# A change to a kernel

A Trainium2 kernel in raw Bass. Each change is traced through the code before it is run; then its result is given, and at the end why.

## The inputs

From the reference program:

~~~python
kernel_name = 'mk_xattn_ffn_d1_seqx_r8_71bc03'
~~~

The reference program's inputs, by name, type and shape:

~~~text
x: float32 [16, 128, 128]
ctx_1024: float32 [16, 128, 128]
L0_xattn_Wq: float32 [8, 64]
L0_xattn_bq: float32 [64]
L0_xattn_Wk: float32 [8, 64]
L0_xattn_bk: float32 [64]
L0_xattn_Wv: float32 [8, 64]
L0_xattn_bv: float32 [64]
L0_xattn_Wo: float32 [1024, 128]
L0_xattn_bo: float32 [128]
L0_ffn_router_w: float32 [128, 8]
L0_ffn_wv: float32 [8, 128, 512]
L0_ffn_sv: float32 [8, 1, 512]
L0_ffn_w: float32 [8, 128, 512]
L0_ffn_s: float32 [8, 1, 512]
L0_ffn_w1: float32 [8, 512, 128]
L0_ffn_s1: float32 [8, 1, 128]
~~~

## The kernel

This version passes the check below. Parts that the changes do not touch are left out, as marked.

~~~python
from contextlib import ExitStack
import concourse.bass as bass
from concourse import mybir
ALU = mybir.AluOpType
ACT = mybir.ActivationFunctionType
AX_X = mybir.AxisListType.X
F32 = mybir.dt.float32
I32 = mybir.dt.int32
P = 128
NT = 16
G = 4
NG = NT // G
H = 16
HD = 8
DK = 64
QW = (HD + 1) * H
E = 8
F = 512
FC = F // P
TOP = 2
ROWW = P + 2
TOKENS = NT * P
REGION = TOKENS + P
TILES = (TOP * TOKENS + E * (P - 1)) // P
SPARE = TOP * G
assert SPARE >= TILES - TOP * TOKENS // P
ROWS = E * REGION + SPARE * P
NOWHERE = 1 << 20
XB = 6
EPS = 1e-5
SCALE = DK ** -0.5
def xattn_moe_kernel(nc, x, ctx, Wq, bq, Wk, bk, Wv, bv, Wo, bo, router_w, wv, sv, w, s, w1, s1, out):
    stack = ExitStack()
    with stack:
        def sb(name, shape, dt=F32):
            return stack.enter_context(nc.sbuf_tensor(name, shape, dt))
        def sem(name):
            return stack.enter_context(nc.semaphore(name))
        bank = [stack.enter_context(nc.psum_tensor(f"bank{i}", [P, 512], F32)) for i in range(8)]
        routed = nc.dram_tensor("routed", [ROWS, ROWW], F32, kind="Internal").ap()
        expert_out = nc.dram_tensor("expert_out", [TOP * TOKENS, P], F32, kind="Internal").ap()
        ident = sb("ident", [P, P])
        ones = sb("ones", [P, P])
        before = sb("before", [P, P])
# ... lines 45 to 47 left out
        pause_dve, pause_act = sb("pause_dve", [P, 1]), sb("pause_act", [P, 1])
# ... lines 49 to 61 left out
        bv_rep = sb("bv_rep", [P, P])
        wv_diag = sb("wv_diag", [P, HD * (P + H)])
        wo_sb = sb("wo_sb", [P, HD, P])
# ... lines 65 to 69 left out
        router = sb("router", [P, E])
# ... lines 71 to 74 left out
        x2 = sb("x2", [P, NT, P])
# ... lines 76 to 83 left out
        qk = sb("qk", [P, 2, HD, H * H])
        neg_max = sb("neg_max", [P, 2, H])
        shifted = sb("shifted", [P, 2, H, H])
        probs = sb("probs", [P, 2, H, H])
        rowsum = sb("rowsum", [P, 2, H])
        rowinv = sb("rowinv", [P, 2, H])
        pv = sb("pv", [P, 2, H * HD, H])
        z0 = sb("z0", [P, 2, P])
        z = sb("z", [P, 2, P])
        zT = sb("zT", [P, 2, P])
        stats2 = sb("stats2", [P, G, 6])
        mv2 = sb("mv2", [P, G, 2])
        vtmp2 = sb("vtmp2", [P, G])
        rstd2 = sb("rstd2", [P, G])
        shift2 = sb("shift2", [P, G])
        rows = sb("rows", [P, G, TOP, ROWW])
        dest = sb("dest", [P, NT, TOP])
        gates = sb("gates", [P, TOP, G])
        rows_i = rows[:, :, :, :].bitcast(I32)
        xn2 = sb("xn2", [P, G, P])
        xn2T = sb("xn2T", [P, G, P])
        r1 = sb("r1", [P, G])
        r2 = sb("r2", [P, G, E])
        r3 = sb("r3", [P, G, E])
# ... lines 108 to 132 left out
        w1_sb = sb("w1_sb", [P, E * F])
        sv_rows = sb("sv_rows", [E * FC, P])
        sv_col = sb("sv_col", [P, E * FC])
# ... lines 136 to 142 left out
        hidT = x_flat[:, 0:2 * F].rearrange("p (b n) -> p b n", b=2)
        yo = x_flat[:, 2 * F:2 * F + XB * P].rearrange("p (b n) -> p b n", b=XB)
        xs_i = xs[:, :, :].bitcast(I32)
        got = pv[:, :, :, :].rearrange("p a (q m) g -> p (a q) (m g)", q=2)
        fin = qk[:, :, :, :].rearrange("p a (q i) s -> p (a q) (i s)", q=2)
        ld_small, ld_wo, ld_bo, ld_router, ld_sv = (sem(n) for n in (
            "ld_small", "ld_wo", "ld_bo", "ld_router", "ld_sv"))
        ld_x = [sem(f"ld_x{g}") for g in range(NG)]
        ld_ctx = [sem(f"ld_ctx{g}") for g in range(NG)]
        ld_wv, ld_wg, ld_gs, ld_w1, ld_s1 = (sem(n) for n in ("ld_wv", "ld_wg", "ld_gs", "ld_w1", "ld_s1"))
        pool_set = sem("pool_set")
        setup_pe, setup_dve, setup_step = sem("setup_pe"), sem("setup_dve"), sem("setup_step")
# ... lines 155 to 157 left out
        bias_ready, xb_ready, ctx_turned = sem("bias_ready"), sem("xb_ready"), sem("ctx_turned")
        xn_ready, xnT_psum, xnT_ready = sem("xn_ready"), sem("xnT_psum"), sem("xnT_ready")
        q_psum, q_ready, qk_ready = sem("q_psum"), sem("q_ready"), sem("qk_ready")
        s_psum, max_ready, s_shifted = sem("s_psum"), sem("max_ready"), sem("s_shifted")
        p_ready, sum_ready, inv_ready = sem("p_ready"), sem("sum_ready"), sem("inv_ready")
        pv_ready, z0_ready, z_ready = sem("pv_ready"), sem("z0_ready"), sem("z_ready")
        zT_psum, zT_ready, o_psum, x2_ready = (sem(n) for n in ("zT_psum", "zT_ready", "o_psum", "x2_ready"))
        sv_ready = sem("sv_ready")
        st2_ready, w1_scaled, g_scaled = sem("st2_ready"), sem("w1_scaled"), sem("g_scaled")
        mv2_ready, eps2_ready, rstd2_ready, shift2_ready = (
            sem(n) for n in ("mv2_ready", "eps2_ready", "rstd2_ready", "shift2_ready"))
        xn2_ready, carry_ready, meta_ready = sem("xn2_ready"), sem("carry_ready"), sem("meta_ready")
        rows_ready, xn2T_psum, xn2T_ready, logits_psum = (
            sem(n) for n in ("rows_ready", "xn2T_psum", "xn2T_ready", "logits_psum"))
        logits_shifted, logits_exp, picked_ready, rank_psum, pos_ready = (
            sem(n) for n in ("logits_shifted", "logits_exp", "picked_ready", "rank_psum", "pos_ready"))
        route_step = sem("route_step")
        scattered = sem("scattered")
# ... lines 176 to 186 left out
        POOL_SET = 16
        AHEAD = 2
        NORM, LOGITS, PLACES = 7, 8, 9
        SENDS = {9: 2, 10: 2, 11: 2, 12: 2}
        assert sum(SENDS.values()) == G * TOP
        def tile_at(g, j, lag):
            t = g * G + (AHEAD + j - lag)
            if isinstance(t, int) and not 0 <= t < NT:
                return None
            return t, (AHEAD + j - lag) % 2
        def group_at(g, j, lag):
            if (AHEAD + j - lag) % G:
                return None
            n = g + (AHEAD + j - lag) // G
            return None if isinstance(n, int) and not 0 <= n < NG else (n,)
        def second_on(t):
            return not isinstance(t, int) or t >= 2
        def first_on(t):
            return not isinstance(t, int) or t >= 1
        def attention_steps(eng, step):
            for g in (-1, 0):
                for j in range(G):
                    step(g, j)
            with eng.Fori(1, NG - 1) as g:
                for j in range(G):
                    step(g, j)
            for g in (NG - 1, NG):
                for j in range(G):
                    step(g, j)
        SENT = 16 * G * TOP
        full = (TILES - 3) // XB
        assert TILES - 3 == full * XB
        def ffn_steps(eng, step):
            for k in range(-3, XB):
                step(0, k)
            with eng.Fori(1, full) as i:
                for k in range(XB):
                    step(i, k)
            for k in range(3):
                step(full, k)
        def ffn_tile(i, k, ahead):
            c = 1 + k + ahead
            if isinstance(i, int) and not 0 <= i * XB + c < TILES:
                return None
            return i * XB + c, c, i
        def uses(i, c):
            return i + (c // XB + 1)
        with nc.Block() as block:
            @block.sync
            def _(sp):
# ... lines 237 to 256 left out
                def load(i, c):
                    if not (isinstance(i, int) and i == 0):
                        sp.wait_ge(y_sent[c], 16 * i)
                    r0 = sp.value_load(row_off[0:1, bass.ds(i * XB + c, 1)], min_val=0, max_val=ROWS - P)
                    sp.dma_start(xs[:, c, :], routed[bass.ds(r0, P), :]).then_inc(xs_loaded[c], 16)
# ... lines 262 to 269 left out
                for b in range(XB):
                    sp.wait_ge(y_sent[b], 16 * len(range(b, TILES, XB)))
                pairs = expert_out.rearrange("(t p k) d -> p t (k d)", p=P, k=TOP)
                for g in range(NG):
                    sp.dma_start(got[:, g, :].rearrange("p (t n) -> p t n", t=G),
                                 pairs[:, G * g:G * g + G, :]).then_inc(got_rows[g], 16)
                for g in range(NG):
                    sp.wait_ge(fin_ready, g + 1)
                    sp.dma_start(out.rearrange("t p d -> p t d")[:, G * g:G * g + G, :],
                                 x2[:, G * g:G * g + G, :]).then_inc(stored, 16)
                sp.wait_ge(stored, 16 * NG)
            @block.gpsimd
# ... lines 282 to 284 left out
                def built(ins):
                    steps[0] += 1
                    ins.then_inc(pool_set, 1)
                    pool.wait_ge(pool_set, steps[0])
# ... lines 289 to 315 left out
                def spare_tile(n):
                    r0 = E * REGION + n * P
                    pool.dma_start(routed[r0:r0 + P, :], pad_rows[:, :]).then_inc(scattered, 16)
# ... lines 319 to 324 left out
                def step(g, j):
                    if a := group_at(g, j, NORM):
                        n, = a
                        pool.wait_ge(mv2_ready, n * G + G)
                        pool.tensor_tensor(vtmp2[:, :], mv2[:, :, 1], eps[:, 0:G], ALU.add).then_inc(eps2_ready, 1)
                        pool.wait_ge(eps2_ready, n + 1)
                        pool.tensor_tensor(rstd2[:, :], vtmp2[:, :], minus_half[:, 0:G], ALU.pow).then_inc(rstd2_ready, 1)
                    if a := tile_at(g, j, 1):
                        t, b = a
                        if isinstance(t, int) and t == 0:
                            pool.wait_ge(bias_ready, 1)
                            pool.tensor_tensor(xb[:, :, :], x_sb[:, :, :],
                                               out_bias[:, :].unsqueeze(1).to_broadcast([P, NT, P]),
                                               ALU.add).then_inc(xb_ready, 1)
                            pool.wait_ge(ctx_turned, NG)
                        pool.wait_ge(p_ready, t + 1)
                        if second_on(t):
                            pool.wait_ge(z0_ready, t - 1)
                        pool.tensor_tensor(
                            pv[:, b, :, :].rearrange("p (h i) g -> p h i g", h=H),
                            probs[:, b, :, :].unsqueeze(2).to_broadcast([P, H, HD, H]),
                            ctx_ig[:, t, :, :].unsqueeze(1).to_broadcast([P, H, HD, H]), ALU.mult).then_inc(pv_ready, 1)
                    if isinstance(g, int) and g <= 0:
                        spare_tile((g + 1) * G + j)
                    sent = 0
                    for lag, many in SENDS.items():
                        if a := group_at(g, j, lag):
                            n, = a
                            if sent == 0:
                                pool.wait_ge(rows_ready, (n + 2) * TOP)
                                pool.wait_ge(meta_ready, (n + 1) * 2)
                                pool.wait_ge(pos_ready, n + 2)
                            for m in range(sent, sent + many):
                                pool.indirect_dma_start(
                                    out=routed[:, :],
                                    out_offset=bass.IndirectOffsetOnAxis(ap=pos[:, m // TOP, m % TOP:m % TOP + 1], axis=0),
                                    in_=rows[:, m // TOP, m % TOP, :], in_offset=None,
                                    bounds_check=last_row).then_inc(scattered, 16)
                        sent += many
# ... lines 364 to 373 left out
            def _(act):
# ... lines 375 to 386 left out
                def turn(g):
                    at = slice(g * G, g * G + G)
                    act.wait_ge(ld_ctx[g], 16)
                    nc.scalar.copy(ctx_ig[:, at, :, :],
                                   ctx_sb[:, at, :].rearrange("p t (h i) -> p t i h", h=H)).then_inc(ctx_turned, 1)
                turn(0)
                def step(g, j):
# ... lines 394 to 415 left out
                    if a := tile_at(g, j, 1):
                        t, b = a
                        act.wait_ge(s_shifted, t + 1)
                        if second_on(t):
                            act.wait_ge(pv_ready, t - 1)
                            act.wait_ge(sum_ready, t - 1)
                        nc.scalar.activation(probs[:, b, :, :], shifted[:, b, :, :], ACT.Exp).then_inc(p_ready, 1)
                    if a := group_at(g, j, LOGITS):
                        n, = a
                        act.wait_ge(logits_shifted, n + 1)
                        nc.scalar.activation(r3[:, :, :], r2[:, :, :], ACT.Exp).then_inc(logits_exp, 1)
                    if a := tile_at(g, j, 4):
# ... lines 428 to 431 left out
                        for c in range(2):
                            chunk = w1_sb[:, bass.ds((t * 2 + c) * P, P)]
                            nc.scalar.activation(chunk, chunk, ACT.Copy, scale=sv_col[:, bass.ds(t * 2 + c, 1)]).then_inc(w1_scaled, 1)
                    if a := tile_at(g, j, 2):
                        t, b = a
                        act.wait_ge(zT_psum, t + 1)
                        if second_on(t):
                            act.wait_ge(o_psum, t - 1)
                        nc.scalar.copy(zT[:, b, :], bank[4][:, 0:P]).then_inc(zT_ready, 1)
                    if a := tile_at(g, j, 2):
                        t, b = a
                        act.wait_ge(o_psum, t + 1)
                        nc.scalar.copy(x2[:, t, :], bank[5][:, 0:P]).then_inc(x2_ready, 1)
                    if a := group_at(g, j, PLACES):
                        n, = a
                        act.wait_ge(xn2_ready, n * G + G)
                        act.wait_ge(scattered, (n + 1) * SENT)
                        for k in range(TOP):
                            nc.scalar.copy(rows[:, :, k, 0:P], xn2[:, :, :]).then_inc(rows_ready, 1)
                    if a := group_at(g, j, NORM):
                        n, = a
                        act.wait_ge(shift2_ready, n + 1)
                        act.wait_ge(rows_ready, (n + 1) * TOP)
                        act.wait_ge(xn2T_psum, n + 1)
                        for m in range(G):
                            t = n * G + m
                            nc.scalar.activation(xn2[:, m, :], x2[:, t, :], ACT.Identity, scale=rstd2[:, m:m + 1],
                                                 bias=shift2[:, m:m + 1]).then_inc(xn2_ready, 1)
                        act.wait_ge(xn2T_psum, n + 2)
                        act.wait_ge(logits_psum, n + 1)
                        nc.scalar.copy(xn2T[:, :, :].rearrange("p t n -> p (t n)"), bank[6][:, :]).then_inc(xn2T_ready, 1)
                attention_steps(act, step)
                nc.scalar.activation(pause_act[:, :], eps[:, 0:1], ACT.Gelu_apprx_tanh)
                act.wait_ge(table_ready, 1)
# ... lines 466 to 490 left out
            def _(pe):
# ... lines 492 to 496 left out
                nc.tensor.transpose(bank[0][0:DK, 16:17 + HD], k9[:, :], ident[0:HD + 1, 0:HD + 1])
                nc.tensor.transpose(bank[0][:, 32:33 + HD], v9[:, :], ident[0:HD + 1, 0:HD + 1]).then_inc(setup_pe, 1)
                pe.wait_ge(setup_dve, 1)
                nc.tensor.matmul(bank[1][:, 0:HD + 1], qT_rep[:, :, :].rearrange("p h i -> p (h i)"), kT[:, :],
                                 start=True, stop=True)
                nc.tensor.matmul(bank[1][:, 16:17 + HD], bq_rep[:, :], kT[:, :], start=True, stop=True).then_inc(setup_pe, 1)
                pe.wait_ge(setup_dve, 4)
                def output_projection():
                    pe.wait_ge(ld_sv, 16)
                    nc.tensor.transpose(bank[6][:, 0:E * FC], sv_rows[:, :], ident[0:E * FC, 0:E * FC])
                    pe.wait_ge(ld_wo, 16)
                    for c in range(HD):
                        nc.tensor.matmul(bank[4][:, 0:P], wv_diag[:, c * P:c * P + P], wo_sb[:, c, :],
                                         start=(c == 0), stop=(c == HD - 1))
                    for c in range(HD):
                        mm = nc.tensor.matmul(bank[5][:, 0:P], bv_rep[:, :], wo_sb[:, c, :],
                                              start=(c == 0), stop=(c == HD - 1))
                    mm.then_inc(setup_pe, 1)
                def step(g, j):
                    if a := tile_at(g, j, -1):
                        t, b = a
# ... lines 518 to 524 left out
                    if a := tile_at(g, j, -2):
                        t, b = a
                        pe.wait_ge(xn_ready, t + 1)
                        if first_on(t):
                            pe.wait_ge(xnT_ready, t)
                        nc.tensor.transpose(bank[0][:, 0:P], xn[:, b, :], ident[:, :]).then_inc(xnT_psum, 1)
                    if isinstance(g, int) and (g, j) == (-1, 1):
                        output_projection()
                    if a := group_at(g, j, LOGITS):
                        n, = a
                        pe.wait_ge(xn2T_ready, n + 2)
                        pe.wait_ge(pos_ready, n + 1)
                        for m in range(G):
                            mm = nc.tensor.matmul(bank[7][:, m * E:m * E + E], xn2T[:, m, :], router[:, :],
                                                  start=True, stop=True)
                        mm.then_inc(logits_psum, 1)
                    if a := tile_at(g, j, 0):
                        t, b = a
                        pe.wait_ge(qk_ready, t + 1)
# ... lines 544 to 547 left out
                        for i in range(HD):
                            mm = nc.tensor.matmul(bank[2 + b][:, 0:H * H], ident[:, :], qk[:, b, i, :],
                                                  start=False, stop=(i == HD - 1))
                        mm.then_inc(s_psum, 1)
                    if a := group_at(g, j, PLACES):
                        n, = a
                        pe.wait_ge(picked_ready, n + 1)
                        rank = bank[7][:, 64:64 + G * E]
                        flat = picked[:, :, :].rearrange("p t e -> p (t e)")
# ... lines 557 to 569 left out
                    if a := tile_at(g, j, 2):
# ... lines 571 to 574 left out
                        if first_on(t):
                            pe.wait_ge(x2_ready, t)
                        nc.tensor.matmul(bank[5][:, 0:P], zT[:, b, :], o_proj[:, :], start=True, stop=False)
                        nc.tensor.matmul(bank[5][:, 0:P], ident[:, :], xb[:, t, :], start=False, stop=True).then_inc(o_psum, 1)
                    if a := group_at(g, j, NORM):
                        n, = a
                        pe.wait_ge(xn2T_ready, n + 1)
                        for m in range(G):
                            pe.wait_ge(xn2_ready, n * G + (m + 1))
                            mm = nc.tensor.transpose(bank[6][:, m * P:m * P + P], xn2[:, m, :], ident[:, :])
                        mm.then_inc(xn2T_psum, 1)
                pe.wait_ge(ld_router, 16)
                attention_steps(pe, step)
                pe.wait_ge(carry_ready, NG)
                nc.tensor.matmul(bank[6][:, 0:E], ones[:, :], carry[:, :], start=True, stop=True).then_inc(counts_psum, 1)
                pe.wait_ge(table_ready, 1)
                pe.wait_ge(w1_scaled, E * FC)
# ... lines 592 to 631 left out
            def _(dve):
                v = nc.vector
                chain = [0]
                def small(ins):
                    chain[0] += 1
                    ins.then_inc(setup_step, 1)
                    dve.wait_ge(setup_step, chain[0])
# ... lines 639 to 653 left out
                def statistics(g):
                    dve.wait_ge(ld_x[g], 16)
                    for t in range(g * G, g * G + G):
                        v.bn_stats(stats[:, t, :], x_sb[:, t, :]).then_inc(ln1_stats, 1)
                    for t in range(g * G, g * G + G):
                        dve.wait_ge(ln1_stats, t + 1)
                        v.bn_aggr(mv[:, t, :], stats[:, t, :]).then_inc(ln1_mv, 1)
                def shifts(g):
                    at = slice(g * G, g * G + G)
                    dve.wait_ge(ln1_rstd, g + 1)
                    dve.wait_ge(ln1_mv, g * G + G)
                    v.scalar_tensor_tensor(shift[:, at], mv[:, at, 0], -1.0, rstd[:, at], ALU.mult, ALU.mult).then_inc(ln1_shift, 1)
# ... lines 666 to 678 left out
                def output_projection():
                    dve.wait_ge(setup_pe, 3)
                    dve.wait_ge(ld_bo, 16)
                    v.tensor_tensor(out_bias[:, :], bank[5][:, 0:P], bo_b[:, :], ALU.add).then_inc(bias_ready, 1)
                    v.tensor_copy(o_proj[:, :], bank[4][:, 0:P]).then_inc(setup_dve, 1)
                    v.tensor_copy(sv_col[:, :], bank[6][:, 0:E * FC]).then_inc(sv_ready, 1)
                CHAIN = 21
                def step(g, j):
                    done = [0]
                    def routed_step(n, ins):
                        done[0] += 1
                        ins.then_inc(route_step, 1)
                        dve.wait_ge(route_step, n * CHAIN + done[0])
                    def wide(x):
                        return x.unsqueeze(2).to_broadcast([P, G, E])
                    if a := tile_at(g, j, 0):
                        t, b = a
                        if isinstance(t, int) and t < G:
                            dve.wait_ge(ctx_turned, min(t * G + 1, NG))
                        dve.wait_ge(q_ready, t + 1)
                        if second_on(t):
                            dve.wait_ge(s_psum, t - 1)
                        v.tensor_tensor(qk[:, b, :, :].rearrange("p i (h g) -> p i h g", h=H),
                                        q_sb[:, b, 0:HD, :].unsqueeze(3).to_broadcast([P, HD, H, H]),
                                        ctx_ig[:, t, :, :].unsqueeze(2).to_broadcast([P, HD, H, H]),
                                        ALU.mult).then_inc(qk_ready, 1)
                        if isinstance(t, int) and t == 0:
                            output_projection()
                    if a := tile_at(g, j, 1):
                        t, b = a
                        dve.wait_ge(s_psum, t + 1)
                        scores = bank[2 + b][:, 0:H * H].rearrange("p (h g) -> p h g", h=H)
                        v.tensor_reduce(neg_max[:, b, :], scores, AX_X, ALU.max, negate=True).then_inc(max_ready, 1)
                        dve.wait_ge(max_ready, t + 1)
                        if second_on(t):
                            dve.wait_ge(p_ready, t - 1)
                        v.tensor_tensor(shifted[:, b, :, :], scores,
                                        neg_max[:, b, :].unsqueeze(2).to_broadcast([P, H, H]), ALU.add).then_inc(s_shifted, 1)
                    def best_expert(n, k):
                        gate = gates[:, k, :]
                        routed_step(n, v.tensor_reduce(gate, route_p[:, :, :], AX_X, ALU.max))
                        routed_step(n, v.tensor_tensor(eq[:, :, :], route_p[:, :, :], wide(gate), ALU.is_equal))
                        routed_step(n, v.tensor_tensor(eq[:, :, :], eq[:, :, :], rev[:, :, :], ALU.mult))
                        routed_step(n, v.tensor_reduce(best[:, :], eq[:, :, :], AX_X, ALU.max))
                        routed_step(n, v.tensor_tensor(pick[:, k, :, :], rev[:, :, :], wide(best[:, :]), ALU.is_equal))
                    if a := group_at(g, j, LOGITS):
                        n, = a
                        dve.wait_ge(logits_psum, n + 2)
                        logits = bank[7][:, 0:G * E].rearrange("p (t e) -> p t e", t=G)
                        routed_step(n, v.tensor_reduce(r1[:, :], logits, AX_X, ALU.max, negate=True))
                        v.tensor_tensor(r2[:, :, :], logits, wide(r1[:, :]), ALU.add).then_inc(logits_shifted, 1)
                    if a := group_at(g, j, PLACES):
                        n, = a
# ... lines 732 to 734 left out
                        best_expert(n, 1)
                        v.tensor_tensor(picked[:, :, :], pick[:, 0, :, :], pick[:, 1, :, :], ALU.add).then_inc(picked_ready, 1)
                    if a := tile_at(g, j, 2):
                        t, b = a
                        dve.wait_ge(pv_ready, t + 1)
                        v.tensor_reduce(z0[:, b, :], pv[:, b, :, :], AX_X, ALU.add).then_inc(z0_ready, 1)
                    if a := tile_at(g, j, 1):
                        t, b = a
                        dve.wait_ge(p_ready, t + 1)
                        v.tensor_reduce(rowsum[:, b, :], probs[:, b, :, :], AX_X, ALU.add).then_inc(sum_ready, 1)
                        dve.wait_ge(sum_ready, t + 1)
                        v.reciprocal(rowinv[:, b, :], rowsum[:, b, :]).then_inc(inv_ready, 1)
                    if a := tile_at(g, j, 2):
                        t, b = a
                        dve.wait_ge(z0_ready, t + 1)
                        dve.wait_ge(inv_ready, t + 1)
                        if second_on(t):
                            dve.wait_ge(zT_psum, t - 1)
                        v.tensor_tensor(z[:, b, :].rearrange("p (h i) -> p h i", h=H),
                                        z0[:, b, :].rearrange("p (h i) -> p h i", h=H),
                                        rowinv[:, b, :].unsqueeze(2).to_broadcast([P, H, HD]), ALU.mult).then_inc(z_ready, 1)
                    if a := group_at(g, j, NORM):
                        n, = a
                        dve.wait_ge(rstd2_ready, n + 1)
                        v.scalar_tensor_tensor(shift2[:, :], mv2[:, :, 0], -1.0, rstd2[:, :],
                                               ALU.mult, ALU.mult).then_inc(shift2_ready, 1)
                    if a := tile_at(g, j, 3):
                        t, b = a
                        dve.wait_ge(x2_ready, t + 1)
                        m = (AHEAD + j - 3) % G
                        v.bn_stats(stats2[:, m, :], x2[:, t, :]).then_inc(st2_ready, 1)
                        dve.wait_ge(st2_ready, t + 1)
                        v.memset(pause_dve[:, :], 0.0)
                        v.bn_aggr(mv2[:, m, :], stats2[:, m, :]).then_inc(mv2_ready, 1)
                    if a := group_at(g, j, LOGITS):
                        n, = a
                        done[0] = 1
# ... lines 772 to 776 left out
                    if a := group_at(g, j, PLACES):
                        n, = a
                        done[0] = 15
                        dve.wait_ge(rank_psum, n + 1)
                        dve.wait_ge(scattered, (n + 1) * SENT)
                        v.tensor_copy(rows_i[:, :, :, P], dest[:, bass.ds(n * G, G), :]).then_inc(meta_ready, 1)
                        v.tensor_copy(rows[:, :, :, P + 1].rearrange("p t k -> p k t"), gates[:, :, :]).then_inc(meta_ready, 1)
                        rank = bank[7][:, 64:64 + G * E].rearrange("p (t e) -> p t e", t=G)
                        routed_step(n, v.tensor_tensor(slot[:, :, :], rank, region0[:, :, :], ALU.add))
                        for k in range(TOP):
# ... lines 787 to 795 left out
                def table(ins):
                    tab[0] += 1
                    ins.then_inc(table_step, 1)
                    dve.wait_ge(table_step, tab[0])
# ... lines 800 to 820 left out
                def ffn(i, k):
# ... lines 822 to 829 left out
                    if a := ffn_tile(i, k, -1):
# ... lines 831 to 833 left out
                        v.scalar_tensor_tensor(yo[:, c % XB, :], bank[6][:, 0:P], xs[:, c % XB, P + 1:P + 2],
                                               s1_sb[:, bass.ds(off, P)], ALU.mult, ALU.mult).then_inc(yo_ready, 1)
                ffn_steps(dve, ffn)
                for g in range(NG):
                    dve.wait_ge(got_rows[g], 16)
                    two = got[:, g, :].rearrange("p (t k d) -> p t k d", t=G, k=TOP)
                    part = fin[:, g, 0:G * P].rearrange("p (t d) -> p t d", t=G)
                    v.tensor_tensor(part, two[:, :, 0, :], two[:, :, 1, :], ALU.add).then_inc(pair_sum, 1)
                    dve.wait_ge(pair_sum, g + 1)
                    at = x2[:, G * g:G * g + G, :]
                    v.tensor_tensor(at, at, part, ALU.add).then_inc(fin_ready, 1)
_INS = ['x', 'ctx_1024', 'L0_xattn_Wq', 'L0_xattn_bq', 'L0_xattn_Wk', 'L0_xattn_bk', 'L0_xattn_Wv', 'L0_xattn_bv',
        'L0_xattn_Wo', 'L0_xattn_bo', 'L0_ffn_router_w', 'L0_ffn_wv', 'L0_ffn_sv', 'L0_ffn_w', 'L0_ffn_s',
        'L0_ffn_w1', 'L0_ffn_s1']
_OUTS = [((16, 128, 128), 'float32')]
def kernel(**inputs):
# ... lines 850 to 855 left out
    for name in _INS:
        a = _np.ascontiguousarray(inputs[name])
        arrays[f"in_{name}_dram"] = a
        args.append(nc.dram_tensor(f"in_{name}_dram", a.shape, _mybir.dt.from_np(a.dtype), kind="ExternalInput").ap())
    for i, (shape, dtype) in enumerate(_OUTS):
        dt = _mybir.dt.from_np(_np.dtype(dtype))
        args.append(nc.dram_tensor(f"out_{i}_dram", shape, dt, kind="ExternalOutput").ap())
    xattn_moe_kernel(nc, *args)
    r = _run(nc, [arrays], core_ids=[0])
    got = tuple(r.results[0][f"out_{i}_dram"] for i in range(len(_OUTS)))
    return got[0]
~~~

## The check

Each version is built for the chip and then run in the instruction-level simulator with its race detector on. The run must end, and the outputs must be finite and agree with the reference within bounds. A version can fail by a data race, a semaphore race, a deadlock, NaN or inf, wrong values, a read of memory that it has not written, or a refusal by the build. The simulator fills memory that was never written with NaN and refuses most reads of bytes that still belong to an earlier tile.

## Change 1, to the kernel above

~~~diff
--- before.py
+++ after.py
@@ -84,11 +84,10 @@
         qk = sb("qk", [P, 2, HD, H * H])
         neg_max = sb("neg_max", [P, 2, H])
         shifted = sb("shifted", [P, 2, H, H])
-        probs = sb("probs", [P, 2, H, H])
-        rowsum = sb("rowsum", [P, 2, H])
+        sums_in = sb("sums_in", [P, 2, P + H, H])
         rowinv = sb("rowinv", [P, 2, H])
-        pv = sb("pv", [P, 2, H * HD, H])
-        z0 = sb("z0", [P, 2, P])
+        pv, probs = sums_in[:, :, 0:P, :], sums_in[:, :, P:P + H, :]
+        z0 = sb("z0", [P, 2, P + H])
         z = sb("z", [P, 2, P])
         zT = sb("zT", [P, 2, P])
         stats2 = sb("stats2", [P, G, 6])
@@ -143,7 +142,8 @@
         hidT = x_flat[:, 0:2 * F].rearrange("p (b n) -> p b n", b=2)
         yo = x_flat[:, 2 * F:2 * F + XB * P].rearrange("p (b n) -> p b n", b=XB)
         xs_i = xs[:, :, :].bitcast(I32)
-        got = pv[:, :, :, :].rearrange("p a (q m) g -> p (a q) (m g)", q=2)
+        got = [sums_in[:, g // 2, (g % 2) * (P // 2):(g % 2 + 1) * (P // 2), :].rearrange("p m g -> p (m g)")
+               for g in range(NG)]
         fin = qk[:, :, :, :].rearrange("p a (q i) s -> p (a q) (i s)", q=2)
         ld_small, ld_wo, ld_bo, ld_router, ld_sv = (sem(n) for n in (
             "ld_small", "ld_wo", "ld_bo", "ld_router", "ld_sv"))
@@ -159,7 +159,7 @@
         xn_ready, xnT_psum, xnT_ready = sem("xn_ready"), sem("xnT_psum"), sem("xnT_ready")
         q_psum, q_ready, qk_ready = sem("q_psum"), sem("q_ready"), sem("qk_ready")
         s_psum, max_ready, s_shifted = sem("s_psum"), sem("max_ready"), sem("s_shifted")
-        p_ready, sum_ready, inv_ready = sem("p_ready"), sem("sum_ready"), sem("inv_ready")
+        p_ready, inv_ready = sem("p_ready"), sem("inv_ready")
         pv_ready, z0_ready, z_ready = sem("pv_ready"), sem("z0_ready"), sem("z_ready")
         zT_psum, zT_ready, o_psum, x2_ready = (sem(n) for n in ("zT_psum", "zT_ready", "o_psum", "x2_ready"))
         sv_ready = sem("sv_ready")
@@ -271,7 +271,7 @@
                     sp.wait_ge(y_sent[b], 16 * len(range(b, TILES, XB)))
                 pairs = expert_out.rearrange("(t p k) d -> p t (k d)", p=P, k=TOP)
                 for g in range(NG):
-                    sp.dma_start(got[:, g, :].rearrange("p (t n) -> p t n", t=G),
+                    sp.dma_start(got[g].rearrange("p (t n) -> p t n", t=G),
                                  pairs[:, G * g:G * g + G, :]).then_inc(got_rows[g], 16)
                 for g in range(NG):
                     sp.wait_ge(fin_ready, g + 1)
@@ -417,37 +417,8 @@
                         t, b = a
                         act.wait_ge(s_shifted, t + 1)
                         if second_on(t):
-                            act.wait_ge(pv_ready, t - 1)
-                            act.wait_ge(sum_ready, t - 1)
+                            act.wait_ge(z0_ready, t - 1)
                         nc.scalar.activation(probs[:, b, :, :], shifted[:, b, :, :], ACT.Exp).then_inc(p_ready, 1)
-                    if a := group_at(g, j, LOGITS):
-                        n, = a
-                        act.wait_ge(logits_shifted, n + 1)
-                        nc.scalar.activation(r3[:, :, :], r2[:, :, :], ACT.Exp).then_inc(logits_exp, 1)
-                    if a := tile_at(g, j, 4):
-                        t, b = a
-                        if isinstance(t, int) and t == 0:
-                            act.wait_ge(ld_w1, 16)
-                            act.wait_ge(sv_ready, 1)
-                        for c in range(2):
-                            chunk = w1_sb[:, bass.ds((t * 2 + c) * P, P)]
-                            nc.scalar.activation(chunk, chunk, ACT.Copy, scale=sv_col[:, bass.ds(t * 2 + c, 1)]).then_inc(w1_scaled, 1)
-                    if a := tile_at(g, j, 2):
-                        t, b = a
-                        act.wait_ge(zT_psum, t + 1)
-                        if second_on(t):
-                            act.wait_ge(o_psum, t - 1)
-                        nc.scalar.copy(zT[:, b, :], bank[4][:, 0:P]).then_inc(zT_ready, 1)
-                    if a := tile_at(g, j, 2):
-                        t, b = a
-                        act.wait_ge(o_psum, t + 1)
-                        nc.scalar.copy(x2[:, t, :], bank[5][:, 0:P]).then_inc(x2_ready, 1)
-                    if a := group_at(g, j, PLACES):
-                        n, = a
-                        act.wait_ge(xn2_ready, n * G + G)
-                        act.wait_ge(scattered, (n + 1) * SENT)
-                        for k in range(TOP):
-                            nc.scalar.copy(rows[:, :, k, 0:P], xn2[:, :, :]).then_inc(rows_ready, 1)
                     if a := group_at(g, j, NORM):
                         n, = a
                         act.wait_ge(shift2_ready, n + 1)
@@ -457,9 +428,42 @@
                             t = n * G + m
                             nc.scalar.activation(xn2[:, m, :], x2[:, t, :], ACT.Identity, scale=rstd2[:, m:m + 1],
                                                  bias=shift2[:, m:m + 1]).then_inc(xn2_ready, 1)
+                    if a := group_at(g, j, LOGITS):
+                        n, = a
+                        act.wait_ge(logits_shifted, n + 1)
+                        nc.scalar.activation(r3[:, :, :], r2[:, :, :], ACT.Exp).then_inc(logits_exp, 1)
+                    if a := tile_at(g, j, 4):
+                        t, b = a
+                        if isinstance(t, int) and t == 0:
+                            act.wait_ge(ld_w1, 16)
+                            act.wait_ge(sv_ready, 1)
+                        for c in range(2):
+                            chunk = w1_sb[:, bass.ds((t * 2 + c) * P, P)]
+                            nc.scalar.activation(chunk, chunk, ACT.Copy, scale=sv_col[:, bass.ds(t * 2 + c, 1)]).then_inc(w1_scaled, 1)
+                    if a := group_at(g, j, NORM):
+                        n, = a
                         act.wait_ge(xn2T_psum, n + 2)
                         act.wait_ge(logits_psum, n + 1)
                         nc.scalar.copy(xn2T[:, :, :].rearrange("p t n -> p (t n)"), bank[6][:, :]).then_inc(xn2T_ready, 1)
+                    if a := tile_at(g, j, 2):
+                        t, b = a
+                        act.wait_ge(zT_psum, t + 1)
+                        if second_on(t):
+                            act.wait_ge(o_psum, t - 1)
+                        nc.scalar.copy(zT[:, b, :], bank[4][:, 0:P]).then_inc(zT_ready, 1)
+                    if a := tile_at(g, j, 2):
+                        t, b = a
+                        act.wait_ge(o_psum, t + 1)
+                        nc.scalar.copy(x2[:, t, :], bank[5][:, 0:P]).then_inc(x2_ready, 1)
+                    if a := group_at(g, j, PLACES):
+                        n, = a
+                        act.wait_ge(xn2_ready, n * G + G)
+                        act.wait_ge(scattered, (n + 1) * SENT)
+                        for k in range(TOP):
+                            nc.scalar.copy(rows[:, :, k, 0:P], xn2[:, :, :]).then_inc(rows_ready, 1)
+                        nc.scalar.copy(rows_i[:, :, :, P], dest[:, bass.ds(n * G, G), :]).then_inc(meta_ready, 1)
+                        act.wait_ge(picked_ready, n + 1)
+                        nc.scalar.copy(rows[:, :, :, P + 1].rearrange("p t k -> p k t"), gates[:, :, :]).then_inc(meta_ready, 1)
                 attention_steps(act, step)
                 nc.scalar.activation(pause_act[:, :], eps[:, 0:1], ACT.Gelu_apprx_tanh)
                 act.wait_ge(table_ready, 1)
@@ -500,18 +504,18 @@
                 nc.tensor.matmul(bank[1][:, 0:HD + 1], qT_rep[:, :, :].rearrange("p h i -> p (h i)"), kT[:, :],
                                  start=True, stop=True)
                 nc.tensor.matmul(bank[1][:, 16:17 + HD], bq_rep[:, :], kT[:, :], start=True, stop=True).then_inc(setup_pe, 1)
+                pe.wait_ge(setup_dve, 2)
+                pe.wait_ge(ld_sv, 16)
+                nc.tensor.transpose(bank[6][:, 0:E * FC], sv_rows[:, :], ident[0:E * FC, 0:E * FC])
+                pe.wait_ge(ld_wo, 16)
+                for c in range(HD):
+                    nc.tensor.matmul(bank[4][:, 0:P], wv_diag[:, c * P:c * P + P], wo_sb[:, c, :],
+                                     start=(c == 0), stop=(c == HD - 1))
+                for c in range(HD):
+                    mm = nc.tensor.matmul(bank[5][:, 0:P], bv_rep[:, :], wo_sb[:, c, :],
+                                          start=(c == 0), stop=(c == HD - 1))
+                mm.then_inc(setup_pe, 1)
                 pe.wait_ge(setup_dve, 4)
-                def output_projection():
-                    pe.wait_ge(ld_sv, 16)
-                    nc.tensor.transpose(bank[6][:, 0:E * FC], sv_rows[:, :], ident[0:E * FC, 0:E * FC])
-                    pe.wait_ge(ld_wo, 16)
-                    for c in range(HD):
-                        nc.tensor.matmul(bank[4][:, 0:P], wv_diag[:, c * P:c * P + P], wo_sb[:, c, :],
-                                         start=(c == 0), stop=(c == HD - 1))
-                    for c in range(HD):
-                        mm = nc.tensor.matmul(bank[5][:, 0:P], bv_rep[:, :], wo_sb[:, c, :],
-                                              start=(c == 0), stop=(c == HD - 1))
-                    mm.then_inc(setup_pe, 1)
                 def step(g, j):
                     if a := tile_at(g, j, -1):
                         t, b = a
@@ -528,16 +532,6 @@
                         if first_on(t):
                             pe.wait_ge(xnT_ready, t)
                         nc.tensor.transpose(bank[0][:, 0:P], xn[:, b, :], ident[:, :]).then_inc(xnT_psum, 1)
-                    if isinstance(g, int) and (g, j) == (-1, 1):
-                        output_projection()
-                    if a := group_at(g, j, LOGITS):
-                        n, = a
-                        pe.wait_ge(xn2T_ready, n + 2)
-                        pe.wait_ge(pos_ready, n + 1)
-                        for m in range(G):
-                            mm = nc.tensor.matmul(bank[7][:, m * E:m * E + E], xn2T[:, m, :], router[:, :],
-                                                  start=True, stop=True)
-                        mm.then_inc(logits_psum, 1)
                     if a := tile_at(g, j, 0):
                         t, b = a
                         pe.wait_ge(qk_ready, t + 1)
@@ -549,6 +543,13 @@
                             mm = nc.tensor.matmul(bank[2 + b][:, 0:H * H], ident[:, :], qk[:, b, i, :],
                                                   start=False, stop=(i == HD - 1))
                         mm.then_inc(s_psum, 1)
+                    if a := group_at(g, j, NORM):
+                        n, = a
+                        pe.wait_ge(xn2T_ready, n + 1)
+                        for m in range(G):
+                            pe.wait_ge(xn2_ready, n * G + (m + 1))
+                            mm = nc.tensor.transpose(bank[6][:, m * P:m * P + P], xn2[:, m, :], ident[:, :])
+                        mm.then_inc(xn2T_psum, 1)
                     if a := group_at(g, j, PLACES):
                         n, = a
                         pe.wait_ge(picked_ready, n + 1)
@@ -578,11 +579,12 @@
                         nc.tensor.matmul(bank[5][:, 0:P], ident[:, :], xb[:, t, :], start=False, stop=True).then_inc(o_psum, 1)
                     if a := group_at(g, j, NORM):
                         n, = a
-                        pe.wait_ge(xn2T_ready, n + 1)
+                        pe.wait_ge(xn2T_ready, n + 2)
+                        pe.wait_ge(pos_ready, n + 1)
                         for m in range(G):
-                            pe.wait_ge(xn2_ready, n * G + (m + 1))
-                            mm = nc.tensor.transpose(bank[6][:, m * P:m * P + P], xn2[:, m, :], ident[:, :])
-                        mm.then_inc(xn2T_psum, 1)
+                            mm = nc.tensor.matmul(bank[7][:, m * E:m * E + E], xn2T[:, m, :], router[:, :],
+                                                  start=True, stop=True)
+                        mm.then_inc(logits_psum, 1)
                 pe.wait_ge(ld_router, 16)
                 attention_steps(pe, step)
                 pe.wait_ge(carry_ready, NG)
@@ -682,6 +684,7 @@
                     v.tensor_tensor(out_bias[:, :], bank[5][:, 0:P], bo_b[:, :], ALU.add).then_inc(bias_ready, 1)
                     v.tensor_copy(o_proj[:, :], bank[4][:, 0:P]).then_inc(setup_dve, 1)
                     v.tensor_copy(sv_col[:, :], bank[6][:, 0:E * FC]).then_inc(sv_ready, 1)
+                output_projection()
                 CHAIN = 21
                 def step(g, j):
                     done = [0]
@@ -693,8 +696,8 @@
                         return x.unsqueeze(2).to_broadcast([P, G, E])
                     if a := tile_at(g, j, 0):
                         t, b = a
-                        if isinstance(t, int) and t < G:
-                            dve.wait_ge(ctx_turned, min(t * G + 1, NG))
+                        if isinstance(t, int) and t in (0, G):
+                            dve.wait_ge(ctx_turned, 1 if t == 0 else NG)
                         dve.wait_ge(q_ready, t + 1)
                         if second_on(t):
                             dve.wait_ge(s_psum, t - 1)
@@ -702,13 +705,18 @@
                                         q_sb[:, b, 0:HD, :].unsqueeze(3).to_broadcast([P, HD, H, H]),
                                         ctx_ig[:, t, :, :].unsqueeze(2).to_broadcast([P, HD, H, H]),
                                         ALU.mult).then_inc(qk_ready, 1)
-                        if isinstance(t, int) and t == 0:
-                            output_projection()
                     if a := tile_at(g, j, 1):
                         t, b = a
                         dve.wait_ge(s_psum, t + 1)
                         scores = bank[2 + b][:, 0:H * H].rearrange("p (h g) -> p h g", h=H)
                         v.tensor_reduce(neg_max[:, b, :], scores, AX_X, ALU.max, negate=True).then_inc(max_ready, 1)
+                    if a := tile_at(g, j, 3):
+                        t, b = a
+                        dve.wait_ge(x2_ready, t + 1)
+                        m = (AHEAD + j - 3) % G
+                        v.bn_stats(stats2[:, m, :], x2[:, t, :]).then_inc(st2_ready, 1)
+                    if a := tile_at(g, j, 1):
+                        t, b = a
                         dve.wait_ge(max_ready, t + 1)
                         if second_on(t):
                             dve.wait_ge(p_ready, t - 1)
@@ -721,6 +729,18 @@
                         routed_step(n, v.tensor_tensor(eq[:, :, :], eq[:, :, :], rev[:, :, :], ALU.mult))
                         routed_step(n, v.tensor_reduce(best[:, :], eq[:, :, :], AX_X, ALU.max))
                         routed_step(n, v.tensor_tensor(pick[:, k, :, :], rev[:, :, :], wide(best[:, :]), ALU.is_equal))
+                    if a := group_at(g, j, NORM):
+                        n, = a
+                        dve.wait_ge(rstd2_ready, n + 1)
+                        v.scalar_tensor_tensor(shift2[:, :], mv2[:, :, 0], -1.0, rstd2[:, :],
+                                               ALU.mult, ALU.mult).then_inc(shift2_ready, 1)
+                        dve.wait_ge(shift2_ready, n + 1)
+                    if a := tile_at(g, j, 3):
+                        t, b = a
+                        m = (AHEAD + j - 3) % G
+                        dve.wait_ge(st2_ready, t + 1)
+                        v.memset(pause_dve[:, :], 0.0)
+                        v.bn_aggr(mv2[:, m, :], stats2[:, m, :]).then_inc(mv2_ready, 1)
                     if a := group_at(g, j, LOGITS):
                         n, = a
                         dve.wait_ge(logits_psum, n + 2)
@@ -737,35 +757,15 @@
                     if a := tile_at(g, j, 2):
                         t, b = a
                         dve.wait_ge(pv_ready, t + 1)
-                        v.tensor_reduce(z0[:, b, :], pv[:, b, :, :], AX_X, ALU.add).then_inc(z0_ready, 1)
-                    if a := tile_at(g, j, 1):
-                        t, b = a
-                        dve.wait_ge(p_ready, t + 1)
-                        v.tensor_reduce(rowsum[:, b, :], probs[:, b, :, :], AX_X, ALU.add).then_inc(sum_ready, 1)
-                        dve.wait_ge(sum_ready, t + 1)
-                        v.reciprocal(rowinv[:, b, :], rowsum[:, b, :]).then_inc(inv_ready, 1)
-                    if a := tile_at(g, j, 2):
-                        t, b = a
+                        v.tensor_reduce(z0[:, b, :], sums_in[:, b, :, :], AX_X, ALU.add).then_inc(z0_ready, 1)
                         dve.wait_ge(z0_ready, t + 1)
+                        v.reciprocal(rowinv[:, b, :], z0[:, b, P:P + H]).then_inc(inv_ready, 1)
                         dve.wait_ge(inv_ready, t + 1)
                         if second_on(t):
                             dve.wait_ge(zT_psum, t - 1)
                         v.tensor_tensor(z[:, b, :].rearrange("p (h i) -> p h i", h=H),
-                                        z0[:, b, :].rearrange("p (h i) -> p h i", h=H),
+                                        z0[:, b, 0:P].rearrange("p (h i) -> p h i", h=H),
                                         rowinv[:, b, :].unsqueeze(2).to_broadcast([P, H, HD]), ALU.mult).then_inc(z_ready, 1)
-                    if a := group_at(g, j, NORM):
-                        n, = a
-                        dve.wait_ge(rstd2_ready, n + 1)
-                        v.scalar_tensor_tensor(shift2[:, :], mv2[:, :, 0], -1.0, rstd2[:, :],
-                                               ALU.mult, ALU.mult).then_inc(shift2_ready, 1)
-                    if a := tile_at(g, j, 3):
-                        t, b = a
-                        dve.wait_ge(x2_ready, t + 1)
-                        m = (AHEAD + j - 3) % G
-                        v.bn_stats(stats2[:, m, :], x2[:, t, :]).then_inc(st2_ready, 1)
-                        dve.wait_ge(st2_ready, t + 1)
-                        v.memset(pause_dve[:, :], 0.0)
-                        v.bn_aggr(mv2[:, m, :], stats2[:, m, :]).then_inc(mv2_ready, 1)
                     if a := group_at(g, j, LOGITS):
                         n, = a
                         done[0] = 1
@@ -779,8 +779,6 @@
                         done[0] = 15
                         dve.wait_ge(rank_psum, n + 1)
                         dve.wait_ge(scattered, (n + 1) * SENT)
-                        v.tensor_copy(rows_i[:, :, :, P], dest[:, bass.ds(n * G, G), :]).then_inc(meta_ready, 1)
-                        v.tensor_copy(rows[:, :, :, P + 1].rearrange("p t k -> p k t"), gates[:, :, :]).then_inc(meta_ready, 1)
                         rank = bank[7][:, 64:64 + G * E].rearrange("p (t e) -> p t e", t=G)
                         routed_step(n, v.tensor_tensor(slot[:, :, :], rank, region0[:, :, :], ALU.add))
                         for k in range(TOP):
@@ -836,7 +834,7 @@
                 ffn_steps(dve, ffn)
                 for g in range(NG):
                     dve.wait_ge(got_rows[g], 16)
-                    two = got[:, g, :].rearrange("p (t k d) -> p t k d", t=G, k=TOP)
+                    two = got[g].rearrange("p (t k d) -> p t k d", t=G, k=TOP)
                     part = fin[:, g, 0:G * P].rearrange("p (t d) -> p t d", t=G)
                     v.tensor_tensor(part, two[:, :, 0, :], two[:, :, 1, :], ALU.add).then_inc(pair_sum, 1)
                     dve.wait_ge(pair_sum, g + 1)
~~~

### Trace

**Step 1. Hunks in order.**
- Buffers: `probs` and `pv` become views of `sums_in` [P, 2, 144, 16]; `z0` grows to 144; `rowsum` goes.
- `got` becomes a list of four slices of `sums_in`.
- `sum_ready` goes.
- SP's final loads use `got[g]`.
- ACT: Exp waits on `z0_ready`; NORM is split in two and moved up; two meta copies arrive in PLACES.
- PE setup: the output projection (banks 4, 5, 6) moves before the steps, behind `setup_dve` 2.
- PE step: NORM transposes (bank 6) move up; the logits matmuls (bank 7) move from LOGITS to the end of NORM.
- DVE: `output_projection()` runs before the steps; the `ctx_turned` waits change; `bn_stats`, `shift2` and `bn_aggr` move up; the two reductions merge; the meta copies leave.
- The pair sum reads `got[g]`.

**Step 2. Shapes and space.** `sums_in[:, b, :, :]` is [P, 144, 16], reduced on X into `z0[:, b, :]`, [P, 144]. Rows 0..127 are `pv` and 128..143 are `probs`. `rowinv` reads `z0[:, b, P:P + H]`, 16 values, and `z` reads `z0[:, b, 0:P]`. `z0` adds 128 bytes per partition and `rowsum` gives back 128, so the total does not move. `got[g]` for g=3 is `sums_in[:, 1, 64:128, :]`, 1024 elements, equal to G·TOP·P. It stays clear of the `probs` rows.

**Step 3. Does the merged reduction see finished inputs?** DVE waits `pv_ready, t + 1`. Pool raised that after its own `pool.wait_ge(p_ready, t + 1)`, so Exp's output is ordered by the chain. `z0_ready, t + 1` precedes the reciprocal and `inv_ready, t + 1` precedes `z`: both same-engine reads, which the Trainium skill's Vector engine page says need a semaphore, have one.

**Step 4. Overwrite of `probs[b]`.** At t=2, ACT waits `z0_ready, 1`: tile 0 was reduced, and that reduction came after pool's multiply on tile 0. Both readers are covered by one wait. Pool's own `z0_ready, t - 1` covers `pv[b]`. The removed `pv_ready` and `sum_ready` waits lose nothing.

**Step 5. Group timing.** With AHEAD=2, group n has NORM (lag 7) at g=n+1, j=1, LOGITS at j=2 and PLACES at j=3. Sends start at j=3 and end at g=n+2, j=2.

**Step 6. Meta copies on ACT: is `gates` complete, and when is it rewritten?** `act.wait_ge(picked_ready, n + 1)` follows `best_expert(n, 1)`, whose writes each pass through `routed_step` with a wait. The columns P and P+1 of `rows` are rewritten after `act.wait_ge(scattered, (n + 1) * SENT)`; for n=0 that is 128, the eight spare tiles. The next write of `gates` is no earlier than group n+1's j=2 work. Pool at g=n+1, j=3 waits `meta_ready, (n + 1) * 2`; its next `pv`, one step later, raises `pv_ready`, which DVE awaits at g=n+2, j=1 before z0. That is before j=2, so the overwrite is ordered.

**Step 7. Meta copy operands.** `dest` is fp32 and `rows_i` is an int32 view; ACT copies in fp32 and casts, and row numbers are small integers. Both sides are [P, G, TOP]. `dest`'s writer is not printed; the old code read it before computing `slot`, and ACT is now behind DVE's picks anyway. Pool sends after `(n + 1) * 2`, matching two increments per group.

**Step 8. ACT NORM moved before zT.** Could ACT and PE block each other at j=1? PE order: scores, transposes, then zT work, o_proj, logits. ACT order: Exp, xn2, xn2T copy, zT copy, x2 copy. The xn2 writes need `shift2_ready`, which DVE gives after `shifted`; `shifted` needs `s_psum` from PE's scores, before the transposes. The xn2T copy needs `xn2T_psum, n + 2`, already issued, and `logits_psum, n + 1`, from the previous group. PE's logits need `xn2T_ready, n + 2`, which ACT supplies before zT. No cycle appears.

**Step 9. Bank 6 and bank 7.** Transposes wait `xn2T_ready, n + 1`, so ACT has emptied bank 6. Early logits write bank 7: could DVE still be reading rank? PE holds `pos_ready, n + 1`, and `xn2T_ready, n + 2` itself follows DVE's `shift2` of this group, issued after the preceding step's bank 7 reads. The rank matmuls at j=3 wait `picked_ready`, after DVE used the logits.

**Step 10. DVE reorder.** At j=1, `bn_aggr` writes `mv2[:, 0]` of the next group. `dve.wait_ge(rstd2_ready, n + 1)` covers pool's read and the added `dve.wait_ge(shift2_ready, n + 1)` covers DVE's own. `st2_ready, t + 1` still precedes `bn_aggr`. The early `x2_ready, t + 1` at lag 3 needs ACT's preceding step, whose zT depends on DVE work already issued. At j=3 that ACT step contains no PLACES wait ahead of x2. The mover does not stall the ring.

**Step 11. `ctx_turned`.** Tiles 0..3 need only `turn(0)`, count 1. Tile 4 is reached at g=0, j=2, a Python integer, and waits for 4; loop tiles begin at T=6. The other turns are in lines left out. Pool still waits NG before its first multiply.

**Step 12. Setup.** PE's projection reads `wv_diag` and `bv_rep` after `setup_dve` 2, where 4 stood before. Which buffers those counts cover is in lines left out, so it cannot be settled here. `setup_pe` remains 1, 2, 3 in the same order, and DVE's `setup_pe` 3 is reachable, since PE then needs only `setup_dve` 2 and loads. Banks 4, 5 and 6 have no earlier printed user. PE's first later use of them follows DVE's copies through `qk_ready` and beyond.

**Step 13. Final loads.** SP's `got` writes follow all `y_sent` waits, far after the last reduction; `got_rows[g]` precedes each pair sum.

**Step 14. Weighing.** Nothing printed fails. The riskiest new access is ACT's read of `gates` and write of the meta columns, closed by `picked_ready, n + 1`, `scattered` and pool's `meta_ready` chain. The residual doubt is the unseen meaning of `setup_dve` 2, which would show as a race. The forecast is a pass.

Verdict before the run: it passes the check (chance of passing: 82 in 100).

### Result

The version passed the check.

## Why change 1 passed

A near version failed with a data race:

~~~text
RaceCondition: Single-core race (core 0)
WRITE(mv2) without proper synchronization with prior op READ(mv2) which is Pool instruction #45, but this WRITE is only synchronized with Pool instructions through #42.
Prior Instruction I-494 :  PL TensorTensor wait:S[mv2_ready]>=4 out=[dt.float32@vtmp2_set:[[4, 128], [1, 4]]] in=[dt.float32@mv2_set+1:[[8, 128], [2, 4]], dt.float32@eps_set:[[16, 128], [1, 4]]] op=AluOpType.add  update:S[eps2_ready]++1
Current Instruction I-3212 : DVE BNStatsAggregate out=[dt.float32@mv2_set:[[8, 128], [1, 2]]] in=[dt.float32@stats2_set:[[24, 128], [1, 6]]]  update:S[mv2_ready]++1
~~~

From that version to this one:

~~~diff
--- before.py
+++ after.py
@@ -730,4 +730,10 @@
                         routed_step(n, v.tensor_reduce(best[:, :], eq[:, :, :], AX_X, ALU.max))
                         routed_step(n, v.tensor_tensor(pick[:, k, :, :], rev[:, :, :], wide(best[:, :]), ALU.is_equal))
+                    if a := group_at(g, j, NORM):
+                        n, = a
+                        dve.wait_ge(rstd2_ready, n + 1)
+                        v.scalar_tensor_tensor(shift2[:, :], mv2[:, :, 0], -1.0, rstd2[:, :],
+                                               ALU.mult, ALU.mult).then_inc(shift2_ready, 1)
+                        dve.wait_ge(shift2_ready, n + 1)
                     if a := tile_at(g, j, 3):
                         t, b = a
@@ -736,9 +742,4 @@
                         v.memset(pause_dve[:, :], 0.0)
                         v.bn_aggr(mv2[:, m, :], stats2[:, m, :]).then_inc(mv2_ready, 1)
-                    if a := group_at(g, j, NORM):
-                        n, = a
-                        dve.wait_ge(rstd2_ready, n + 1)
-                        v.scalar_tensor_tensor(shift2[:, :], mv2[:, :, 0], -1.0, rstd2[:, :],
-                                               ALU.mult, ALU.mult).then_inc(shift2_ready, 1)
                     if a := group_at(g, j, LOGITS):
                         n, = a
~~~

The easiest place to break was the reuse of `mv2`. At g=1, j=1 DVE reaches `bn_aggr` for tile 4, which is m=0, while group 0's statistics in `mv2` still have two readers: Pool's `eps2` add and DVE's `shift2`.

In the near version the NORM block stood after `bn_aggr`, so nothing made DVE wait for Pool's add. Its message names that pair: I-494, waiting `S[mv2_ready]>=4` and reading `mv2`, against I-3212, `BNStatsAggregate` writing it. The write was synchronized with Pool only through #42, and the read is #45.

In this version `dve.wait_ge(rstd2_ready, n + 1)` comes before `bn_aggr`. Pool computes `rstd2` only after `pool.wait_ge(eps2_ready, n + 1)`, so that count shows the read has finished. The kernel before the change had the same protection, with its NORM block ahead of `bn_aggr`.

The added `dve.wait_ge(shift2_ready, n + 1)` orders DVE's own read too; whether it is needed alone was not run.

The rule, from the code and the message: an overwrite must be ordered after every reader on another engine, here by a wait on a semaphore that follows the reader.

On a chip. No chip run of this version is shown, and a pass in the simulator leaves that open.

The trace in hindsight. Step 10 decided it: `rstd2_ready` covers Pool's read of `mv2`.

Step 6 is false for n=2: "its next `pv`, one step later". At g=4, j=0 `tile_at` with lag 1 gives 17, so there is none; the last is tile 15 at g=3, j=2. The order still holds: Pool passes its `meta_ready` wait before issuing group 3's `rstd2`, which DVE awaits at g=4, j=1, before j=2.

Step 9 is false in "the preceding step's bank 7 reads": the last rank read is at g=n, j=3, two steps back.

Step 7 is false in "ACT is now behind DVE's picks anyway": the copy of `dest` stands ahead of `act.wait_ge(picked_ready, n + 1)`, and for n=3, at g=4, j=3, there is no tile whose zT wait would put ACT behind them.

Step 12's `setup_dve` counts and step 7's `dest` contents rest on left-out lines. The pass settles the `setup_dve` doubt for the simulator only.

To carry over. When a block that overwrites a shared buffer is moved earlier in an engine's queue, check that the wait following the other engine's last read moves ahead of it. Test a chain of waits on the last group too, where some tiles no longer exist.
